# A change to a kernel

A Trainium2 kernel in Tile for eight cores. Each change is traced through the code before it is run; then its result is given, and at the end why.

## The reference

~~~python
import numpy as np
import jax
import jax.numpy as jnp
def _softmax(x, axis=-1):
    return jax.nn.softmax(x, axis=axis)
def _gelu(x):
    return jax.nn.gelu(x, approximate=True)
def _silu(x):
    return jax.nn.silu(x)
def _sigmoid(x):
    return jax.nn.sigmoid(x)
def _layernorm(x, axis=-1, eps=1e-05):
    m = jnp.mean(x, axis=axis, keepdims=True)
    v = jnp.var(x, axis=axis, keepdims=True)
    return (x - m) / jnp.sqrt(v + eps)
def _scatter_add(tgt, idx, src, axis=0):
    return tgt.at[idx].add(src)
def _segment_sum(src, seg, n):
    return jax.ops.segment_sum(src, seg, n)
kernel_name = 'mk_seq_postln_d1_jaxref_r4_92fd38'
def setup_float32(seed: int=0):
    np.random.seed(seed)
    _w = jnp.asarray
    def _L0_attn_setup():
        import jax, jax.numpy as jnp
        import numpy as np
        EMBED_DIM = 256
        PROJ_DIM = 64
        key = jax.random.key(0)
        kx, kq, kk = jax.random.split(key, 3)
        x = jax.random.normal(kx, (8, 1024, EMBED_DIM), dtype=jnp.float32)
        scale = 1.0 / PROJ_DIM ** 0.5
        q_proj = jax.random.normal(kq, (EMBED_DIM, PROJ_DIM), dtype=jnp.float32) * scale
        k_proj = jax.random.normal(kk, (EMBED_DIM, PROJ_DIM), dtype=jnp.float32) * scale
        return {'x': x, 'q_proj': q_proj, 'k_proj': k_proj}
    _L0_attn_in = _L0_attn_setup()
    def _L0_ffn_setup():
        import jax, jax.numpy as jnp
        import numpy as np
        B, S, D, H, E, F, K = (2, 256, 256, 16, 8, 1024, 2)
        EPS = 1e-05
        def _layernorm(x, g, b):
            mu = jnp.mean(x, axis=-1, keepdims=True)
            var = jnp.mean(jnp.square(x - mu), axis=-1, keepdims=True)
            return (x - mu) * jax.lax.rsqrt(var + EPS) * g + b
        key = jax.random.key(0)
        ks = jax.random.split(key, 12)
        w = lambda k, shape: jax.random.normal(k, shape, dtype=jnp.float32) * 0.02
        return {'x': jax.random.normal(ks[0], (B, S, D), dtype=jnp.float32), 'ln1_g': jnp.ones((D,), jnp.float32), 'ln1_b': jnp.zeros((D,), jnp.float32), 'ln2_g': jnp.ones((D,), jnp.float32), 'ln2_b': jnp.zeros((D,), jnp.float32), 'Wq': w(ks[1], (D, D)), 'Wk': w(ks[2], (D, D)), 'Wv': w(ks[3], (D, D)), 'Wo': w(ks[4], (D, D)), 'Wg': w(ks[5], (D, E)), 'W1': w(ks[6], (E, D, F)), 'b1': jnp.zeros((E, F), jnp.float32), 'W2': w(ks[7], (E, F, D)), 'b2': jnp.zeros((E, D), jnp.float32)}
    _L0_ffn_in = _L0_ffn_setup()
    _d = {'L0_attn_x': _L0_attn_in['x'], 'L0_attn_q_proj': _L0_attn_in['q_proj'], 'L0_attn_k_proj': _L0_attn_in['k_proj'], 'L0_ffn_ln1_g': _L0_ffn_in['ln1_g'], 'L0_ffn_ln1_b': _L0_ffn_in['ln1_b'], 'L0_ffn_ln2_g': _L0_ffn_in['ln2_g'], 'L0_ffn_ln2_b': _L0_ffn_in['ln2_b'], 'L0_ffn_Wq': _L0_ffn_in['Wq'], 'L0_ffn_Wk': _L0_ffn_in['Wk'], 'L0_ffn_Wv': _L0_ffn_in['Wv'], 'L0_ffn_Wo': _L0_ffn_in['Wo'], 'L0_ffn_Wg': _L0_ffn_in['Wg'], 'L0_ffn_W1': _L0_ffn_in['W1'], 'L0_ffn_b1': _L0_ffn_in['b1'], 'L0_ffn_W2': _L0_ffn_in['W2'], 'L0_ffn_b2': _L0_ffn_in['b2']}
    _x0 = _d['L0_attn_x']
    _d['L0_attn_x'] = jax.random.normal(jax.random.fold_in(jax.random.key(0), 1), (1, 4096, 256), dtype=_x0.dtype)
    del _x0
    return _d
def reference_float32(L0_attn_x, L0_attn_q_proj, L0_attn_k_proj, L0_ffn_ln1_g, L0_ffn_ln1_b, L0_ffn_ln2_g, L0_ffn_ln2_b, L0_ffn_Wq, L0_ffn_Wk, L0_ffn_Wv, L0_ffn_Wo, L0_ffn_Wg, L0_ffn_W1, L0_ffn_b1, L0_ffn_W2, L0_ffn_b2):
    def _L0_attn_ref(x, q_proj, k_proj):
        import jax, jax.numpy as jnp
        import numpy as np
        EMBED_DIM = 256
        PROJ_DIM = 64
        q_prime = jnp.exp(jnp.einsum('bld,de->ble', x, q_proj))
        k_prime = jnp.exp(jnp.einsum('bld,de->ble', x, k_proj))
        kv = jnp.einsum('ble,bld->bed', k_prime, x)
        num = jnp.einsum('ble,bed->bld', q_prime, kv)
        z = 1.0 / (jnp.sum(q_prime, axis=-1, keepdims=True) + 1e-08)
        return num * z
    def _L0_ffn_ref(x, ln1_g, ln1_b, ln2_g, ln2_b, Wq, Wk, Wv, Wo, Wg, W1, b1, W2, b2):
        import jax, jax.numpy as jnp
        import numpy as np
        B, S, D, H, E, F, K = (2, 256, 256, 16, 8, 1024, 2)
        EPS = 1e-05
        def _layernorm(x, g, b):
            mu = jnp.mean(x, axis=-1, keepdims=True)
            var = jnp.mean(jnp.square(x - mu), axis=-1, keepdims=True)
            return (x - mu) * jax.lax.rsqrt(var + EPS) * g + b
        Bb, Ss, Dd = x.shape
        Dh = Dd // H
        h = _layernorm(x, ln1_g, ln1_b)
        q = (h @ Wq).reshape(Bb, Ss, H, Dh)
        k = (h @ Wk).reshape(Bb, Ss, H, Dh)
        v = (h @ Wv).reshape(Bb, Ss, H, Dh)
        scores = jnp.einsum('bqhd,bkhd->bhqk', q, k) / jnp.sqrt(jnp.float32(Dh))
        attn = jax.nn.softmax(scores, axis=-1)
        ctx = jnp.einsum('bhqk,bkhd->bqhd', attn, v).reshape(Bb, Ss, Dd)
        x = x + ctx @ Wo
        m = _layernorm(x, ln2_g, ln2_b)
        xt = m.reshape(-1, Dd)
        T = xt.shape[0]
        probs = jax.nn.softmax(xt @ Wg, axis=-1)
        wts, idx = jax.lax.top_k(probs, K)
        wts = wts / jnp.sum(wts, axis=-1, keepdims=True)
        h1 = jax.nn.gelu(jnp.einsum('td,edf->etf', xt, W1) + b1[:, None, :])
        ye = jnp.einsum('etf,efd->etd', h1, W2) + b2[:, None, :]
        sel = ye[idx, jnp.arange(T)[:, None], :]
        moe_out = jnp.sum(wts[..., None] * sel, axis=1).reshape(Bb, Ss, Dd)
        return x + moe_out
    x = L0_attn_x
    x = _layernorm(x + _L0_attn_ref(x, L0_attn_q_proj, L0_attn_k_proj), axis=-1)
    x = _layernorm(x + _L0_ffn_ref(x, L0_ffn_ln1_g, L0_ffn_ln1_b, L0_ffn_ln2_g, L0_ffn_ln2_b, L0_ffn_Wq, L0_ffn_Wk, L0_ffn_Wv, L0_ffn_Wo, L0_ffn_Wg, L0_ffn_W1, L0_ffn_b1, L0_ffn_W2, L0_ffn_b2), axis=-1)
    return x
_drawn_inputs = setup_float32
def setup_float32(seed=0):
    import zlib
    import numpy as np
    out = dict(_drawn_inputs(seed))
    spreads = {'L0_ffn_ln1_g': (1.0, 0.6),
     'L0_ffn_ln1_b': (0.0, 0.8),
     'L0_ffn_ln2_g': (1.0, 0.6),
     'L0_ffn_ln2_b': (0.0, 0.409),
     'L0_ffn_b1': (0.0, 0.618),
     'L0_ffn_b2': (0.0, 0.1)}
    factors = {'L0_ffn_Wq': 8.0, 'L0_ffn_Wk': 8.0}
    for name, (base, spread) in spreads.items():
        noise = np.random.default_rng([zlib.crc32(name.encode()), seed]).standard_normal(out[name].shape)
        drawn = base * np.exp(spread * noise) if base else spread * noise
        out[name] = jnp.asarray(drawn.astype(out[name].dtype))
    for name, factor in factors.items():
        out[name] = (out[name] * factor).astype(out[name].dtype)
    return out
def setup_inputs():
    return {k: jnp.asarray(v).astype(jnp.bfloat16) for k, v in setup_float32(0).items()}
def reference(**inputs):
    out = reference_float32(**{k: v.astype(jnp.float32) for k, v in inputs.items()})
    return jax.tree.map(lambda v: v.astype(jnp.bfloat16), out)
~~~

## The kernel

This version passes the check below.

~~~python
import concourse.bass as bass
import concourse.tile as tile
from concourse import mybir
from concourse.masks import make_identity
BF = mybir.dt.bfloat16
F32 = mybir.dt.float32
U32 = mybir.dt.uint32
ACT = mybir.ActivationFunctionType
ALU = mybir.AluOpType
AX = mybir.AxisListType
GROUPS = [list(range(8))]
EPS = 1e-5
NB = 4
NE = 8
SUM_LO = 1e-28
SUM_HI = 1e30
def input_shard_spec():
    return {"L0_attn_x": (None, ("core_a", "core_b", "hbm"), None)}
def kernel(tc, ins, outs):
    nc = tc.nc
    out = outs[0]
    x = ins["L0_attn_x"]
    from contextlib import ExitStack
    with ExitStack() as es:
        const = es.enter_context(tc.sbuf_pool(name="const", bufs=1))
        work = es.enter_context(tc.sbuf_pool(name="work", bufs=2))
        one = es.enter_context(tc.sbuf_pool(name="one", bufs=1))
        pro_cm = tc.sbuf_pool(name="pro", bufs=1)
        pro = pro_cm.__enter__()
        pps = [tc.psum_pool(name="pp", bufs=8)]
        pools = {"pp": pps[0].__enter__()}
        nc.scalar.preload_act_table_set("natural_log_exp_and_others")
        uses = [0]
        def score_tile(shape, dt=F32):
            if "pp" in pools:
                return pools["pp"].tile(shape, dt, name="pp", tag="pp")
            return pools["score"].tile(shape, dt, name="score", tag="score")
        def misc_tile(shape, dt=F32):
            if "pp" in pools:
                return pools["pp"].tile(shape, dt, name="pp", tag="pp")
            uses[0] += 1
            return pools["misc"].tile(shape, dt, name="misc", tag="misc")
        ident = const.tile([128, 128], BF, name="ident")
        make_identity(nc, ident[:])
        xs = pro.tile([128, 4, 256], BF, name="xs")
        nc.sync.dma_start(out=xs[:], in_=x[0, :, :].rearrange("(p t) d -> p t d", t=4))
        wqk = pro.tile([128, 2, 2, 64], BF, name="wqk")
        nc.sync.dma_start(out=wqk[:, 0], in_=ins["L0_attn_k_proj"][:, :].rearrange("(c p) e -> p c e", p=128))
        nc.sync.dma_start(out=wqk[:, 1], in_=ins["L0_attn_q_proj"][:, :].rearrange("(c p) e -> p c e", p=128))
        wraw = pro.tile([128, 2, 2, 256], BF, name="wraw")
        nc.scalar.dma_start(out=wraw[:, 0], in_=ins["L0_ffn_Wq"][:, :].rearrange("(c p) e -> p c e", p=128))
        nc.scalar.dma_start(out=wraw[:, 1], in_=ins["L0_ffn_Wk"][:, :].rearrange("(c p) e -> p c e", p=128))
        rows = const.tile([128, 128], BF, name="rows")
        nc.vector.memset(rows[64:128, :], 0.0)
        nc.sync.dma_start(out=rows[0:64, :], in_=ins["L0_ffn_b1"][:, :].rearrange("e (c p) -> (e c) p", p=128))
        for n, nm in enumerate(["ln1_g", "ln1_b", "ln2_g", "ln2_b"]):
            nc.sync.dma_start(out=rows[64 + 2 * n : 66 + 2 * n, :], in_=ins["L0_ffn_" + nm][:].rearrange("(c p) -> c p", p=128))
        wv = const.tile([128, 2, 256], BF, name="wv")
        nc.sync.dma_start(out=wv[:], in_=ins["L0_ffn_Wv"][:, :].rearrange("(c p) e -> p c e", p=128))
        wo = const.tile([128, 4, 256], BF, name="wo")
        nc.gpsimd.memset(wo[:], 0.0)
        for j in range(4):
            nc.sync.dma_start(
                out=wo[32 * j : 32 * j + 16, :, :], in_=ins["L0_ffn_Wo"][:, :].rearrange("(g j e) d -> j e g d", g=4, j=4)[j]
            )
        wg = const.tile([128, 2, 8], BF, name="wg")
        nc.sync.dma_start(out=wg[:], in_=ins["L0_ffn_Wg"][:, :].rearrange("(c p) e -> p c e", p=128))
        b2 = const.tile([8, 256], BF, name="b2")
        nc.sync.dma_start(out=b2[:], in_=ins["L0_ffn_b2"][:, :])
        w1 = const.tile([128, 8, 2, 1024], BF, name="w1")
        w2 = const.tile([128, 8, 8, 256], BF, name="w2")
        bones = const.tile([128, 4, 32], BF, name="bones")
        nc.vector.memset(bones[:], 0.0)
        for j in range(4):
            nc.vector.memset(bones[32 * j : 32 * j + 32, j, 16:17], 1.0)
        selc = const.tile([128, 4], BF, name="selc")
        for j in range(4):
            nc.vector.tensor_copy(selc[:, j : j + 1], ident[:, 32 * j + 16 : 32 * j + 17])
        onesc = const.tile([128, 1], BF, name="onesc")
        nc.vector.memset(onesc[:], 1.0)
        eps2 = const.tile([128, 1], F32, name="eps2")
        nc.vector.memset(eps2[:], EPS * EPS)
        epsb = const.tile([128, 1], F32, name="epsb")
        nc.vector.memset(epsb[:], EPS)
        kpad = const.tile([128, 2, 2, 4, 4, 32], BF, name="kpad")
        nc.vector.memset(kpad[:], 0.0)
        iota8 = const.tile([128, 8], F32, name="iota8")
        for e in range(NE):
            nc.vector.memset(iota8[:, e : e + 1], float(e))
        order = tc.manual_schedule(engines={mybir.EngineType.PE, mybir.EngineType.Activation})
        order.__enter__()
        bones2 = bones[:].rearrange("p a b -> p (a b)")
        def warm(n, w=512):
            p = (score_tile if "ptl" in pools else misc_tile)([128, 4, 128])
            k = w // 128
            for _ in range(n):
                nc.tensor.matmul(
                    p[:, 0:k, :], lhsT=bones2, rhs=bones2.unsqueeze(1).to_broadcast([128, k, 128]), start=True, stop=True
                )
        warm(5)
        xT = pro.tile([128, 2, 4, 128], BF, name="xT", tag="xT")
        for c in range(2):
            pt = score_tile([128, 4, 128], BF)
            for t in range(4):
                nc.tensor.transpose(pt[:, t, :], xs[:, t, c * 128 : c * 128 + 128], ident[:])
            if c == 0:
                nc.vector.tensor_copy(xT[:, 0], pt[:])
            else:
                nc.scalar.copy(xT[:, 1], pt[:])
        pk = misc_tile([128, 4, 64])
        for t in range(4):
            for c in range(2):
                nc.tensor.matmul(pk[:, t, :], lhsT=xT[:, c, t, :], rhs=wqk[:, 0, c, :], start=c == 0, stop=c == 1)
        kp = pro.tile([128, 4, 64], BF, name="kp", tag="kp")
        nc.scalar.activation(kp[:], pk[:], ACT.Exp)
        pkv = score_tile([64, 256])
        for t in range(4):
            nc.tensor.matmul(pkv[:], lhsT=kp[:, t, :], rhs=xs[:, t, :], start=t == 0, stop=t == 3)
        pq = score_tile([64, 512])
        for c in range(2):
            nc.tensor.matmul(pq[:], lhsT=wqk[:, 1, c, :], rhs=xT[:, c].rearrange("p t k -> p (t k)"), start=c == 0, stop=c == 1)
        kvp = pro.tile([64, 256], BF, name="kvp")
        nc.vector.tensor_copy(kvp[:], pkv[:])
        kva = pro.tile([64, 8, 256], BF, name="kva")
        with tc.collective(replica_groups=GROUPS, shared_outs=[kva[:]], sems=1) as cc:
            cc.remote_dma_broadcast_einops(kva[:], kvp[:], remote_sem=cc.sems[0], repeat="R p f -> S p R f")
            cc.wait_inc(cc.sems[0], 16, acquire=[kva[:]])
        qp = pro.tile([64, 512], BF, name="qp")
        nc.scalar.activation(qp[:], pq[:], ACT.Exp)
        for n in range(2):
            nc.vector.tensor_copy(
                kpad[:, n, :, :, :, 0:16], wraw[:, n].rearrange("p c (g j e) -> p c g j e", g=4, j=4)
            )
        vecs = const.tile([128, 72], F32, name="vecs")
        pv = misc_tile([128, 72], BF)
        nc.tensor.transpose(pv[:], rows[0:72, :], ident[0:72, 0:72])
        nc.vector.tensor_copy(vecs[:], pv[:])
        b1v = vecs[:, 0:64]
        pcm = misc_tile([128, 4])
        nc.tensor.matmul(pcm[:, 0:1], lhsT=bones[:].rearrange("p a b -> p (a b)"), rhs=onesc[:], start=True, stop=True)
        cm = const.tile([128, 1], F32, name="cm")
        nc.vector.tensor_scalar(cm[:], pcm[:, 0:1], 1.0 / 32, None, op0=ALU.mult)
        ncm = const.tile([128, 1], F32, name="ncm")
        nc.vector.tensor_scalar(ncm[:], pcm[:, 0:1], -1.0 / 32, None, op0=ALU.mult)
        pz = misc_tile([128, 4])
        for t in range(4):
            nc.tensor.matmul(pz[:, t : t + 1], lhsT=qp[:, t * 128 : t * 128 + 128], rhs=onesc[0:64, :], start=True, stop=True, skip_group_check=True)
        zr = const.tile([128, 4], F32, name="zr")
        nc.vector.tensor_scalar(zr[:], pz[:], 1e-8, None, op0=ALU.add)
        nc.vector.reciprocal(zr[:], zr[:])
        warm(8, 128)
        pks = misc_tile([64, 256])
        for r in range(8):
            nc.tensor.matmul(pks[:], lhsT=ident[0:64, 0:64], rhs=kva[:, r, :], start=r == 0, stop=r == 7)
        kvs = pro.tile([64, 256], BF, name="kvs")
        nc.vector.tensor_copy(kvs[:], pks[:])
        y = const.tile([128, 4, 256], F32, name="y")
        mv = const.tile([128, 4, 2], F32, name="mv")
        r2 = const.tile([128, 4], F32, name="r2")
        nmr = const.tile([128, 4], F32, name="nmr")
        pns = []
        for u in range(2):
            pn = score_tile([128, 2, 256])
            pns.append(pn)
            for v in range(2):
                t = 2 * u + v
                nc.tensor.matmul(pn[:, v, :], lhsT=qp[:, t * 128 : t * 128 + 128], rhs=kvs[:], start=True, stop=True, skip_group_check=True)
        warm(8)
        hx = pro.tile([128, 4, 256], BF, name="hx")
        hT = const.tile([128, 2, 512], BF, name="hT")
        x1 = y
        for u in range(2):
            for t in (2 * u, 2 * u + 1):
                nc.vector.scalar_tensor_tensor(y[:, t, :], pns[u][:, t - 2 * u, :], zr[:, t : t + 1], xs[:, t, :], op0=ALU.mult, op1=ALU.add)
                st = work.tile([128, 6], F32, name="st")
                nc.vector.bn_stats(st[:], y[:, t, :])
                nc.vector.bn_aggr(mv[:, t, :], st[:])
            sl = slice(2 * u, 2 * u + 2)
            nc.scalar.activation(r2[:, sl], mv[:, sl, 1], ACT.Ln, scale=1.0 + EPS, bias=eps2[:])
            nc.scalar.activation(r2[:, sl], r2[:, sl], ACT.Exp, scale=-0.5)
            if u == 0:
                nc.vector.scalar_tensor_tensor(nmr[:, sl], mv[:, sl, 0], -1.0, r2[:, sl], op0=ALU.mult, op1=ALU.mult)
            for t in (2 * u, 2 * u + 1):
                if u == 0:
                    nc.scalar.activation(hx[:, t, :], y[:, t, :], ACT.Identity, scale=r2[:, t : t + 1], bias=nmr[:, t : t + 1])
                else:
                    nc.vector.tensor_scalar(hx[:, t, :], y[:, t, :], mv[:, t, 0:1], r2[:, t : t + 1], op0=ALU.subtract, op1=ALU.mult)
        for u in range(2):
            ph = score_tile([128, 2, 2, 128], BF)
            for v in range(2):
                for c in range(2):
                    nc.tensor.transpose(ph[:, c, v, :], hx[:, 2 * u + v, c * 128 : c * 128 + 128], ident[:])
                warm(3 if (u, v) == (0, 1) else 2, 256)
            for c in range(2):
                dst = hT[:, c, u * 256 : u * 256 + 256]
                src = ph[:, c].rearrange("p t k -> p (t k)")
                if u == 0:
                    nc.scalar.activation(dst, src, ACT.Identity, scale=vecs[:, 64 + c : 65 + c], bias=vecs[:, 66 + c : 67 + c])
                else:
                    nc.vector.tensor_scalar(dst, src, vecs[:, 64 + c : 65 + c], vecs[:, 66 + c : 67 + c], op0=ALU.mult, op1=ALU.add)
        hall = const.tile([128, 8, 2, 512], BF, name="hall")
        with tc.collective(replica_groups=GROUPS, shared_outs=[hall[:]], sems=1) as cc:
            cc.remote_dma_broadcast_einops(hall[:], hT[:], remote_sem=cc.sems[0], repeat="R p c f -> S p R c f")
            cc.wait_inc(cc.sems[0], 16, acquire=[hall[:]])
        def rstd(dst, var):
            nc.scalar.activation(dst, var, ACT.Ln, bias=epsb[:])
            nc.scalar.activation(dst, dst, ACT.Exp, scale=-0.5)
        KT = const.tile([128, 4, 4096], BF, name="KT")
        V = const.tile([128, 32, 16, 17], BF, name="V")
        nc.gpsimd.memset(V[:, :, :, 16:17], 1.0)
        QT = const.tile([128, 4, 512], BF, name="QT")
        bones2 = bones[:].rearrange("p a b -> p (a b)")
        pid = nc.tensor.partition_id()
        def own(c, o, n):
            return hT[:, c, o : o + n]
        def k_one(s, src, g):
            p = misc_tile([128, 512])
            for c in range(2):
                nc.tensor.matmul(p[:], lhsT=kpad[:, 1, c, g].rearrange("p j e -> p (j e)"), rhs=src(c, 0, 512), start=c == 0, stop=c == 1)
            nc.vector.tensor_scalar(KT[:, g, s * 512 : s * 512 + 512], p[:], cm[:], None, op0=ALU.add)
        def v_proj(s, src, tiles=None):
            for t2 in range(2):
                p = (tiles or misc_tile)([128, 2, 256])
                for u in range(2):
                    t = 2 * t2 + u
                    for c in range(2):
                        nc.tensor.matmul(p[:, u, :], lhsT=src(c, t * 128, 128), rhs=wv[:, c, :], start=c == 0, stop=c == 1)
                nc.vector.tensor_copy(
                    V[:, s * 4 + 2 * t2 : s * 4 + 2 * t2 + 2, :, 0:16], p[:].rearrange("p u (h e) -> p u h e", h=16)
                )
                if t2 == 0:
                    yield
        def kv_other(s):
            slot = (pid + s) & 7
            def src(c, o, n):
                return hall[:, bass.ds(slot, 1), c, o : o + n].rearrange("p a f -> p (a f)")
            for g in range(4):
                k_one(s, src, g)
                yield
            yield from v_proj(s, src)
        I32 = mybir.dt.int32
        def half_bits(dst, src, scale=1.0):
            nc.vector.tensor_scalar(dst.bitcast(I32), src.bitcast(I32), 0.5, 532487669.0, op0=ALU.mult, op1=ALU.add)
        def q_mm(q, g):
            for c in range(2):
                nc.tensor.matmul(q, lhsT=kpad[:, 0, c, g].rearrange("p j e -> p (j e)"), rhs=hT[:, c, :], start=c == 0, stop=c == 1)
        def k_mm(p, g):
            for c in range(2):
                nc.tensor.matmul(p, lhsT=kpad[:, 1, c, g].rearrange("p j e -> p (j e)"), rhs=hT[:, c, :], start=c == 0, stop=c == 1)
        def v_mm(p, t2):
            for u in range(2):
                t = 2 * t2 + u
                for c in range(2):
                    nc.tensor.matmul(
                        p[:, u * 256 : u * 256 + 256], lhsT=hT[:, c, t * 128 : t * 128 + 128], rhs=wv[:, c, :],
                        start=c == 0, stop=c == 1, skip_group_check=True,
                    )
        def q_shift(g, sq, base, p2):
            nc.tensor.matmul(p2, lhsT=bones2, rhs=sq, start=True, stop=True)
            nq = one.tile([128, 512], F32, name="nq", tag="nq")
            half_bits(nq[:], p2)
            nc.vector.scalar_tensor_tensor(QT[:, g, :], nq[:], kap[:, g : g + 1], base, op0=ALU.mult, op1=ALU.add)
        def qk_own(g):
            k_one(0, own, g)
            yield
            q = misc_tile([128, 512])
            q_mm(q[:], g)
            nc.vector.tensor_copy(QT[:, g, :], q[:])
            sq = one.tile([128, 512], BF, name="sq", tag="sq")
            nc.vector.tensor_tensor(sq[:], QT[:, g, :], QT[:, g, :], op=ALU.mult)
            yield
            p2 = misc_tile([128, 512])
            q_shift(g, sq[:], QT[:, g, :], p2[:])
        pk64 = misc_tile([128, 4, 64])
        for g in range(4):
            for c in range(2):
                nc.tensor.matmul(
                    pk64[:, g, :], lhsT=kpad[:, 1, c, g].rearrange("p j e -> p (j e)"), rhs=hT[:, c, 0:64],
                    start=c == 0, stop=c == 1, skip_group_check=True,
                )
        sk64 = pro.tile([128, 4, 64], BF, name="sk64", tag="kp")
        nc.scalar.activation(sk64[:], pk64[:], ACT.Square)
        sqs = pro.tile([128, 2, 512], BF, name="sqs", tag="xT")
        kap = const.tile([128, 4], F32, name="kap")
        qb, kb, vb = [], [], []
        for g in range(2):
            qb.append(misc_tile([128, 512]))
            q_mm(qb[g][:], g)
            nc.scalar.activation(sqs[:, g], qb[g][:], ACT.Square)
            kb.append(misc_tile([128, 512]))
            k_mm(kb[g][:], g)
            nc.scalar.activation(KT[:, g, 0:512], kb[g][:], ACT.Identity, bias=cm[:])
            if g == 0:
                pkn = misc_tile([128, 4, 64])
                nc.tensor.matmul(pkn[:], lhsT=bones2, rhs=sk64[:], start=True, stop=True)
                nc.vector.tensor_reduce(kap[:], pkn[:], axis=AX.X, op=ALU.add)
                half_bits(kap[:], kap[:])
                nc.vector.tensor_scalar(kap[:], kap[:], ncm[:], 2.75 / (1024.0**0.5), op0=ALU.mult, op1=ALU.mult)
        q_shift(0, sqs[:, 0], qb[0][:], misc_tile([128, 512])[:])
        for t2 in range(2):
            p = misc_tile([128, 512])
            v_mm(p[:], t2)
            nc.scalar.copy(V[:, 2 * t2 : 2 * t2 + 2, :, 0:16], p[:].rearrange("p (u h e) -> p u h e", u=2, h=16))
        q_shift(1, sqs[:, 1], qb[1][:], misc_tile([128, 512])[:])
        del pools["pp"]
        pps[0].__exit__(None, None, None)
        pacc = es.enter_context(tc.psum_pool(name="pacc", bufs=1, reuse_waits="tile"))
        pools["misc"] = es.enter_context(tc.psum_pool(name="pms", bufs=1, reuse_waits="tile"))
        psc_cm = tc.psum_pool(name="psc", bufs=2, reuse_waits="tile")
        pools["score"] = psc_cm.__enter__()
        nc.vector.tensor_copy(w1[0:1, :, 0, 0], hall[0:1, :, 0, 0])
        nc.vector.tensor_copy(w2[0:1, :, 0, 0], hall[0:1, :, 0, 0])
        for e in range(NE):
            nc.sync.dma_start(out=w1[:, e], in_=ins["L0_ffn_W1"][e].rearrange("(c p) f -> p c f", p=128))
        for e in range(NE):
            nc.sync.dma_start(out=w2[:, e], in_=ins["L0_ffn_W2"][e].rearrange("(c p) d -> p c d", p=128))
        r1 = const.tile([128, 4], F32, name="r1")
        def finish_x1():
            rstd(r1[:], mv[:, :, 1])
            for t in range(4):
                nc.vector.tensor_scalar(x1[:, t, :], y[:, t, :], mv[:, t, 0:1], r1[:, t : t + 1], op0=ALU.subtract, op1=ALU.mult)
                if t == 1:
                    yield
        pro_cm.__exit__(None, None, None)
        ptp = es.enter_context(tc.sbuf_pool(name="ptp", bufs=4, reuse_waits="tile"))
        fb = es.enter_context(tc.sbuf_pool(name="fb", bufs=1))
        hpp = es.enter_context(tc.sbuf_pool(name="hpp", bufs=1))
        part = const.tile([128, 4, 512], F32, name="part")
        fin = const.tile([128, 4, 256], BF, name="fin")
        xx = const.tile([128, 4, 256], F32, name="xx")
        evs = [hall[:].rearrange("p r c f -> p (r c f)")[:, b * 2048 : b * 2048 + 2048].rearrange("p (r f) -> p r f", r=8) for b in range(NB)]
        acc = pacc.tile([128, 512], F32, name="acc", tag="acc")
        nc.vector.memset(acc[:], 0.0)
        state = {}
        tail = [False]
        heat = [0]
        def bank(shape, dt=F32):
            if tail[0] or not heat[0] or dt != F32:
                return (score_tile(shape, dt) if tail[0] else misc_tile(shape, dt))[:]
            p = misc_tile([128, 512])
            for _ in range(heat[0]):
                nc.tensor.matmul(
                    p[:].rearrange("p (a b) -> p a b", a=4), lhsT=bones2, rhs=bones2.unsqueeze(1).to_broadcast([128, 4, 128]),
                    start=True, stop=True, skip_group_check=True,
                )
            p = p[0 : shape[0], 0 : shape[1] * (shape[2] if len(shape) > 2 else 1)]
            return p if len(shape) == 2 else p.rearrange("p (a b) -> p a b", a=shape[1])
        def ln_stats(src):
            st = work.tile([128, 6], F32, name="st")
            nc.vector.bn_stats(st[:], src)
            m2 = work.tile([128, 2], F32, name="m2")
            nc.vector.bn_aggr(m2[:], st[:])
            return m2
        def ln_apply(dst, src, m2):
            rr = work.tile([128, 1], F32, name="rr")
            rstd(rr[:], m2[:, 1:2])
            nc.vector.tensor_scalar(dst, src, m2[:, 0:1], rr[:], op0=ALU.subtract, op1=ALU.mult)
        hp = hpp.tile([128, 64, 128], BF, name="hp")
        w8s = const.tile([128, NB, 8], F32, name="w8s")
        wTs = const.tile([8, 128], BF, name="wTs")
        bad = const.tile([1, NB], I32, name="bad")
        def one_row(cb, j, sl):
            nc.vector.memset(cb[:], 0.0)
            nc.vector.tensor_copy(cb[32 * j : 32 * j + 32], QT[32 * j : 32 * j + 32, :, sl])
        def shift_to_max(b, cb):
            sl = slice(b * 128, b * 128 + 128)
            pq = score_tile([128, 4, 128])
            for g in range(4):
                for c in range(2):
                    nc.tensor.matmul(
                        pq[:, g, :], lhsT=kpad[:, 0, c, g].rearrange("p j e -> p (j e)"), rhs=hT[:, c, sl],
                        start=c == 0, stop=c == 1, skip_group_check=True,
                    )
            nc.vector.tensor_copy(QT[:, :, sl], pq[:])
            mx = work.tile([128, 16], F32, name="mx", tag="ok")
            nc.vector.memset(mx[:], -3.0e38)
            for j in range(4):
                one_row(cb, j, sl)
                with tc.For_i(0, 8, 1) as seg:
                    for g in range(4):
                        hd = 4 * g + j
                        ps = score_tile([128, 512])
                        nc.tensor.matmul(ps[:], lhsT=cb[:, g, :], rhs=KT[:, g, bass.ds(seg * 512, 512)], start=True, stop=True)
                        t1 = work.tile([128, 1], F32, name="t1", tag="okc")
                        nc.vector.tensor_reduce(t1[:], ps[:], axis=AX.X, op=ALU.max)
                        nc.vector.tensor_tensor(mx[:, hd : hd + 1], mx[:, hd : hd + 1], t1[:], op=ALU.max)
            nm = fb.tile([128, 4, 4, 32], BF, name="nm", tag="p")
            nc.vector.memset(nm[:], 0.0)
            nc.vector.tensor_scalar(nm[:, :, :, 16], mx[:].rearrange("p (g j) -> p g j", g=4), -1.0, None, op0=ALU.mult)
            pt = score_tile([128, 4, 128], BF)
            for g in range(4):
                nc.tensor.transpose(pt[:, g, :], nm[:, g].rearrange("p j e -> p (j e)"), ident[:])
            nc.vector.tensor_tensor(QT[:, :, sl], QT[:, :, sl], pt[:], op=ALU.add)
        def attend_again(b, cb):
            shift_to_max(b, cb)
            sl = slice(b * 128, b * 128 + 128)
            tot = fb.tile([128, 4, 128], F32, name="tot", tag="a")
            nc.vector.memset(tot[:], 0.0)
            for j in (3, 2, 1, 0):
                one_row(cb, j, sl)
                with tc.For_i(0, 32, 1) as kt:
                    ps = score_tile([128, 512])
                    for g in range(4):
                        nc.tensor.matmul(
                            ps[:, g * 128 : g * 128 + 128], lhsT=KT[:, g, bass.ds(kt * 128, 128)],
                            rhs=cb[:, g, :], start=True, stop=True, skip_group_check=True,
                        )
                    P = fb.tile([128, 512], BF, name="P", tag="p")
                    nc.scalar.activation(P[:], ps[:], ACT.Exp, scale=0.25)
                    po = score_tile([128, 4, 128])
                    for g in range(4):
                        nc.tensor.matmul(
                            po[0:17, g, :], lhsT=V[:, bass.ds(kt, 1), 4 * g + j, :].rearrange("p a e -> p (a e)"),
                            rhs=P[:, g * 128 : g * 128 + 128], start=True, stop=True, skip_group_check=True,
                        )
                    nc.vector.tensor_tensor(tot[0:17], tot[0:17], po[0:17], op=ALU.add)
                if j:
                    nc.vector.tensor_copy(tot[32 * j : 32 * j + 17], tot[0:17])
                    nc.vector.memset(tot[0:17], 0.0)
            nc.vector.tensor_copy(cb[:], tot[:])
        def guard(b, last=False):
            v = nc.values_load(bad[0:1, b : b + 1], min_val=0, max_val=1)
            with tc.If(v > 0, preferred_fallthrough_block=False):
                attend_again(b, cbs[b])
                run(chain(b, True))
                run(moe_a(b))
                if last:
                    moe_gelu(b)
                    run(moe_b(b))
        cbs = {}
        half = [False]
        def chain(b, redo=False):
            cb = cbs[b]
            if not tail[0]:
                yield
            pl = bank([128, 16])
            for g in range(4):
                nc.tensor.matmul(pl[:, 4 * g : 4 * g + 4], lhsT=cb[:, g, :], rhs=selc[:], start=True, stop=True, skip_group_check=True)
            rl = work.tile([128, 16], F32, name="rl")
            nc.vector.reciprocal(rl[:], pl)
            if not redo:
                ok = work.tile([128, 16], F32, name="ok", tag="ok")
                nc.vector.tensor_scalar(ok[:], rl[:], 1.0 / SUM_LO, None, op0=ALU.is_le)
                nc.vector.scalar_tensor_tensor(ok[:], rl[:], 1.0 / SUM_HI, ok[:], op0=ALU.is_ge, op1=ALU.mult)
                okc = work.tile([128, 1], F32, name="okc", tag="okc")
                nc.vector.tensor_reduce(okc[:], ok[:], axis=AX.X, op=ALU.add)
                okb = work.tile([128, 1], BF, name="okb")
                nc.vector.tensor_copy(okb[:], okc[:])
            rw = one.tile([128, 16, 32], BF, name="rw", tag="sq")
            nc.vector.tensor_copy(rw[:], rl[:].unsqueeze(2).to_broadcast([128, 16, 32]))
            yield
            pb = bank([128, 4, 128])
            for g in range(4):
                nc.tensor.matmul(
                    pb[:, g, :], lhsT=rw[:, 4 * g : 4 * g + 4, :].rearrange("p j e -> p (j e)"), rhs=ident[:], start=True, stop=True,
                    skip_group_check=True,
                )
            cT = work.tile([128, 512], BF, name="cT")
            nc.vector.tensor_tensor(cT[:].rearrange("p (g q) -> p g q", g=4), cb[:], pb, op=ALU.mult)
            yield
            po2 = bank([128, 260])
            po = po2[:, 0:256]
            if not redo:
                nc.tensor.matmul(po2[0:1, 256:257], lhsT=okb[:], rhs=onesc[:], start=True, stop=True, skip_group_check=True)
            for g in range(4):
                nc.tensor.matmul(po, lhsT=cT[:, g * 128 : g * 128 + 128], rhs=wo[:, g, :], start=g == 0, stop=g == 3, skip_group_check=True)
            x2 = work.tile([128, 256], F32, name="x2")
            nc.vector.tensor_tensor(x2[:], po, x1[:, b, :], op=ALU.add)
            m2 = ln_stats(x2[:])
            if not redo:
                nc.vector.tensor_scalar(bad[:, b : b + 1], po2[0:1, 256:257], 2047.5, None, op0=ALU.is_lt)
            yield
            mh = work.tile([128, 256], BF, name="mh")
            ln_apply(mh[:], x2[:], m2)
            yield
            pT = bank([128, 2, 128], BF)
            for c in range(2):
                nc.tensor.transpose(pT[:, c, :], mh[:, c * 128 : c * 128 + 128], ident[:])
            mT = work.tile([128, 2, 128], BF, name="mT")
            for c in range(2):
                nc.vector.tensor_scalar(mT[:, c, :], pT[:, c, :], vecs[:, 68 + c : 69 + c], vecs[:, 70 + c : 71 + c], op0=ALU.mult, op1=ALU.add)
            nc.vector.tensor_tensor(xx[:, b, :], x2[:], x1[:, b, :], op=ALU.add)
            state[b] = mT
            yield
            pr = bank([128, 8])
            for c in range(2):
                nc.tensor.matmul(pr, lhsT=mT[:, c, :], rhs=wg[:, c, :], start=c == 0, stop=c == 1)
            lg = work.tile([128, 8], F32, name="lg")
            nc.vector.tensor_copy(lg[:], pr)
            m8 = work.tile([128, 8], F32, name="m8")
            nc.vector.max(m8[:], lg[:])
            i8 = work.tile([128, 8], U32, name="i8")
            nc.vector.max_index(i8[:], m8[:], lg[:])
            fi = work.tile([128, 2], F32, name="fi")
            nc.vector.tensor_copy(fi[:], i8[:, 0:2])
            d2 = work.tile([128, 1], F32, name="d2")
            nc.vector.tensor_tensor(d2[:], m8[:, 1:2], m8[:, 0:1], op=ALU.subtract)
            route[b] = (fi, d2)
            if b < NB - 1:
                yield
                second(b)
        def second(b):
            fi, d2 = route[b]
            e2 = work.tile([128, 1], F32, name="e2")
            nc.scalar.activation(e2[:], d2[:], ACT.Exp)
            route[b] = (fi, e2)
        route = {}
        def route_weights(b):
            fi, e2 = route[b]
            wt = work.tile([128, 2], F32, name="wt")
            nc.vector.tensor_scalar(wt[:, 0:1], e2[:], 1.0, None, op0=ALU.add)
            nc.vector.reciprocal(wt[:, 0:1], wt[:, 0:1])
            nc.vector.tensor_tensor(wt[:, 1:2], wt[:, 0:1], e2[:], op=ALU.mult)
            w8 = w8s[:, b, :]
            t8 = work.tile([128, 8], F32, name="t8")
            nc.vector.tensor_scalar(w8, iota8[:], fi[:, 0:1], wt[:, 0:1], op0=ALU.is_equal, op1=ALU.mult)
            nc.vector.tensor_scalar(t8[:], iota8[:], fi[:, 1:2], wt[:, 1:2], op0=ALU.is_equal, op1=ALU.mult)
            nc.vector.tensor_tensor(w8, w8, t8[:], op=ALU.add)
            w8b = work.tile([128, 8], BF, name="w8b")
            nc.vector.tensor_copy(w8b[:], w8)
            return w8b
        def turn(w8b):
            pw = bank([8, 128], BF)
            nc.tensor.transpose(pw, w8b[:], ident[:])
            nc.vector.tensor_copy(wTs[:], pw)
        def moe_a(b):
            mT = state[b]
            def gelu(o, n, src=None):
                dst = hp[:, o : o + n].rearrange("p f t -> p (f t)")
                nc.scalar.activation(dst, dst if src is None else src.rearrange("p f t -> p (f t)"), ACT.Gelu_apprx_tanh)
            late = []
            for k, o in enumerate(range(0, 64, 4)):
                direct = tail[0] and k % 3 == 2
                pu = bank([128, 4, 128])
                for u in range(4):
                    e, fc = divmod(o + u, 8)
                    for c in range(2):
                        nc.tensor.matmul(
                            pu[:, u, :], lhsT=w1[:, e, c, fc * 128 : fc * 128 + 128], rhs=mT[:, c, :], start=c == 0, stop=c == 1 and not direct,
                            skip_group_check=True,
                        )
                    if direct:
                        nc.tensor.matmul(
                            pu[:, u, :], lhsT=rows[:], rhs=ident[:, o + u : o + u + 1].to_broadcast([128, 128]),
                            start=False, stop=True, skip_group_check=True,
                        )
                if not direct:
                    nc.vector.tensor_tensor(
                        hp[:, o : o + 4, :], pu, b1v[:, o : o + 4].unsqueeze(2).to_broadcast([128, 4, 128]), op=ALU.add
                    )
                if tail[0]:
                    late.append((o, pu if direct else None))
                    if len(late) > 1 or k == 15:
                        for lo, lp in late:
                            gelu(lo, 4, lp)
                        late = []
                if k == 4 and b < NB - 1:
                    w8b = route_weights(b)
                yield
            if b < NB - 1:
                turn(w8b)
        def moe_gelu(b):
            if not tail[0]:
                for q in range(4):
                    sl = hp[:, 16 * q : 16 * q + 16].rearrange("p f t -> p (f t)")
                    nc.scalar.activation(sl, sl, ACT.Gelu_apprx_tanh)
            nc.scalar.preload_act_table_set("natural_log_exp_and_others")
        def moe_b(b):
            mo = work.tile([128, 256], F32, name="mo")
            base = xx[:, b, :]
            if b == NB - 1:
                second(b)
                w8b = route_weights(b)
            for e in range(NE):
                if e == (5 if b == NB - 1 else 0):
                    if e:
                        turn(w8b)
                    pd = bank([128, 256])
                    nc.tensor.matmul(pd, lhsT=wTs[:], rhs=b2[:], start=True, stop=True)
                    nc.vector.tensor_tensor(mo[:], pd, base, op=ALU.add)
                    base = mo[:]
                    yield
                pd = bank([128, 256])
                for fc in range(8):
                    nc.tensor.matmul(pd, lhsT=hp[:, e * 8 + fc, :], rhs=w2[:, e, fc, :], start=fc == 0, stop=fc == 7)
                    if fc == 3:
                        half[0] = True
                        yield
                        half[0] = False
                nc.vector.scalar_tensor_tensor(mo[:], pd, w8s[:, b, e : e + 1], base, op0=ALU.mult, op1=ALU.add)
                base = mo[:]
                if e < NE - 1:
                    yield
            m2 = ln_stats(mo[:])
            if b < NB - 1:
                yield
            ln_apply(fin[:, b, :], mo[:], m2)
            if b < NB - 1:
                gather(b)
        def gather(b):
            every = evs[b]
            with tc.collective(replica_groups=GROUPS, shared_outs=[every], sems=1) as cc:
                cc.remote_dma_broadcast_einops(every, fin[:, b, :], remote_sem=cc.sems[0], repeat="R p f -> S p R f")
                cc.wait_inc(cc.sems[0], 16, acquire=[every])
            nc.sync.dma_start(out=out[0].rearrange("(r p t) d -> t p r d", r=8, t=4)[b], in_=every)
        def run(gen, n=None):
            k = 0
            for _ in gen:
                k += 1
                if n is not None and k >= n:
                    return False
            return True
        units0 = [(0, g, kt, j) for g in range(4) for kt in range(4) for j in range(4)]
        units1 = [(1, b, kt, j) for b in range(NB) for kt in range(4, 32) for j in range(4)]
        units = units0 + units1
        chunks = [units[i : i + 3] for i in range(0, len(units), 3)]
        pend = []
        done = []
        filler = []
        kvgen = [None] + [kv_other(s) for s in range(1, 8)]
        kvdone = [True] + [False] * 7
        def need_kv(s):
            if not kvdone[s]:
                run(kvgen[s])
                kvdone[s] = True
        started = set()
        def emit_av(us, PT):
            ph_, b = us[0][1][0:2]
            last = us[-1][1][2:4] == (3 if ph_ == 0 else 31, 3)
            def av(i, kt, j, hd, o, n):
                key = (ph_, b, j)
                nc.tensor.matmul(
                    acc[32 * j : 32 * j + 17, o : o + n],
                    lhsT=V[:, kt, hd, :],
                    rhs=PT[:, i * 512 + o : i * 512 + o + n],
                    start=key not in started,
                    stop=False,
                    skip_group_check=True,
                    tile_position=(0, 32 * j),
                )
                started.add(key)
            if ph_ == 0:
                for i, (_, _, kt, j) in us:
                    av(i, kt, j, 4 * b + j, 0, 512)
                if last:
                    nc.vector.tensor_copy(part[:, b, :], acc[:])
            else:
                for g in range(4):
                    for i, (_, _, kt, j) in us:
                        av(i, kt, j, 4 * g + j, g * 128, 128)
                if last:
                    cb = work.tile([128, 4, 128], BF, name="cb")
                    nc.vector.tensor_tensor(
                        cb[:], acc[:].rearrange("p (g q) -> p g q", g=4), part[:, :, b * 128 : b * 128 + 128], op=ALU.add
                    )
                    cbs[b] = cb
                    done.append(b)
            return last
        qkq = [qk_own(2), qk_own(3), finish_x1()]
        burst = 0
        def fill():
            nonlocal burst
            if not filler:
                return
            kind, g_ = filler[0]
            if side and len(filler) <= 3:
                return
            if kind == "f":
                guard(g_)
                moe_gelu(g_)
                filler.pop(0)
                burst = 2
            elif run(g_, 1):
                filler.pop(0)
        def kv_step():
            for s in range(1, 8):
                if not kvdone[s]:
                    kvdone[s] = run(kvgen[s], 1)
                    return
        side = []
        for ci, ch in enumerate(chunks):
            for (ph_, b, kt, j) in ch:
                if ph_ == 1:
                    need_kv(kt // 4)
                elif b > 1:
                    while len(qkq) > 3 - b + 1:
                        run(qkq.pop(0))
            ps = score_tile([128, 1536])
            for i, (ph_, g, kt, j) in enumerate(ch):
                if ph_ == 0:
                    nc.tensor.matmul(
                        ps[:, i * 512 : i * 512 + 512],
                        lhsT=KT[32 * j : 32 * j + 32, g, kt * 128 : kt * 128 + 128],
                        rhs=QT[32 * j : 32 * j + 32, g, :],
                        start=True,
                        stop=True,
                        tile_position=(32 * j, 0),
                    )
            for g in range(4):
                for i, (ph_, b, kt, j) in enumerate(ch):
                    if ph_ == 1:
                        nc.tensor.matmul(
                            ps[:, i * 512 + g * 128 : i * 512 + g * 128 + 128],
                            lhsT=KT[32 * j : 32 * j + 32, g, kt * 128 : kt * 128 + 128],
                            rhs=QT[32 * j : 32 * j + 32, g, b * 128 : b * 128 + 128],
                            start=True,
                            stop=True,
                            tile_position=(32 * j, 0),
                        )
            n = 512 * len(ch)
            PT = ptp.tile([128, 1536], BF, name="PT")
            nc.scalar.activation(PT[:, 0:n], ps[:, 0:n], ACT.Exp, scale=0.25)
            subs = []
            for i, u in enumerate(ch):
                if subs and subs[-1][-1][1][0:2] == u[0:2]:
                    subs[-1].append((i, u))
                else:
                    subs.append([(i, u)])
            pend.append([(us, PT) for us in subs])
            stop = False
            while len(pend) > 2 and not stop:
                stop = emit_av(*pend[0].pop(0))
                if not pend[0]:
                    pend.pop(0)
            while done:
                b = done.pop(0)
                side.append(chain(b))
                filler += [("g", moe_a(b)), ("f", b), ("g", moe_b(b))]
            if qkq:
                if ci and run(qkq[0], 1):
                    qkq.pop(0)
            elif not all(kvdone):
                kv_step()
            elif burst:
                burst -= 1
                if burst:
                    warm(5)
                else:
                    for _ in range(6):
                        fill()
            else:
                was = uses[0]
                if half[0]:
                    fill()
                elif side:
                    heat[0] = 1
                    if run(side[0], 1):
                        side.pop(0)
                    heat[0] = 0
                    if uses[0] == was:
                        fill()
                else:
                    fill()
                if not side and not filler:
                    warm(2)
        while pend:
            for sub in pend.pop(0):
                emit_av(*sub)
        while len(filler) > 1:
            kind, g_ = filler.pop(0)
            if kind == "f":
                guard(g_)
                moe_gelu(g_)
            else:
                run(g_)
        psc_cm.__exit__(None, None, None)
        tail[0] = pools["ptl"] = True
        pools["score"] = es.enter_context(tc.psum_pool(name="ptl", bufs=6, reuse_waits="tile"))
        b = done.pop(0)
        left = filler[0][1] if filler else iter(())
        for k, _ in enumerate(chain(b)):
            if run(left, 2) and k < 4:
                warm(2)
        run(left)
        run(moe_a(b))
        moe_gelu(b)
        run(moe_b(b))
        guard(b, True)
        order.__exit__(None, None, None)
        gather(b)
~~~

## The check

Each version is built for the chip and then run in the instruction-level simulator with its race detector on. The run must end, and the outputs must be finite and agree with the reference within bounds. A version can fail by a data race, a semaphore race, a deadlock, NaN or inf, wrong values, a read of memory that it has not written, or a refusal by the build. The simulator fills memory that was never written with NaN and refuses most reads of bytes that still belong to an earlier tile. Tile gives a tile its slot at its first write; tiles of one tag take their slots in the order in which the code first writes them, while other ready work may be reordered; a deadlock over slots is found when the kernel is built.

## Change 1, to the kernel above

~~~diff
--- before.py
+++ after.py
@@ -295,7 +295,7 @@
                 nc.tensor.matmul(pkn[:], lhsT=bones2, rhs=sk64[:], start=True, stop=True)
                 nc.vector.tensor_reduce(kap[:], pkn[:], axis=AX.X, op=ALU.add)
                 half_bits(kap[:], kap[:])
-                nc.vector.tensor_scalar(kap[:], kap[:], ncm[:], 2.75 / (1024.0**0.5), op0=ALU.mult, op1=ALU.mult)
+                nc.vector.tensor_scalar(kap[:], kap[:], ncm[:], 400.0 / (1024.0**0.5), op0=ALU.mult, op1=ALU.mult)
         q_shift(0, sqs[:, 0], qb[0][:], misc_tile([128, 512])[:])
         for t2 in range(2):
             p = misc_tile([128, 512])
~~~

### Trace

1. The diff has one hunk. In the `g == 0` branch, the constant of the second `tensor_scalar` on `kap` goes from 2.75/32 = 0.0859 to 400/32 = 12.5. It touches the SBUF tile `kap` [128,4] F32; no pool tag, bank, semaphore, shape or index changes.

2. What does `kap` hold? `bones` has ones in column 32j+16 for rows 32j..32j+31, so `pkn` row 32j+16 holds |k|² for 64 tokens, and other rows hold 0. `half_bits` approximates a square root, giving about 8·rms|k|. `ncm` is -1 on rows 32j+16 and 0 elsewhere. The old value is about -0.69·rms|k|; the new one is -100·rms|k|. The other rows stay 0, since tiny·0 is 0.

3. `q_shift` writes `QT` row 32j+16 = |q|·kap, and `KT` row 32j+16 is 1 through `cm`. With Wq, Wk at spread 0.16 and h of variance near 2.7, a component of q is near 4.2 and |q| near 17. The shift after `scale=0.25` was about -48 and becomes about -7000. The scores span roughly ±70, and bfloat16 holds -28000. Thus `ACT.Exp` gives 0 for practically every key, in both phases.

4. Does this end in zero attention? `acc` and `part` are 0, so `cb` is 0 and `pl` is 0. `nc.vector.reciprocal(rl[:], pl)` gives inf. `rw` is inf, and the product with `ident` contains inf·0, so `pb`, `cT`, `x2`, `mh`, `mT` and `lg` are NaN in the first pass of each block b = 0..3.

5. Is this detected? `ok` is `rl <= 1e28`, which is 0 for inf; the next line gives 1·0 = 0. `okc` is 0, and `po2[0:1, 256:257]` sums the finite `okb` against `onesc`: 0. That column is separate from `po`, and the later `start` clears bits, not data, as the Trainium skill's PSUM page says. Then `bad[:, b]` = (0 < 2047.5) = 1, an int32 inside `values_load`'s 0..1.

6. `guard(b)` now takes its `tc.If`. Does `attend_again` depend on the spoiled shift? `shift_to_max` rewrites `QT[:, :, sl]` from `kpad` and `hT`, so row 16 returns to 0. For j = 0, `one_row` clears `cb` and copies rows 0..31, so K = 128 contracts head 4g only. `seg` 0, 3 and 7 cover keys 0..511, 1536..2047 and 3584..4095. `mx` starts at -3e38, and every column 4g+j is written. `nm` is zeroed before column 16 gets -mx; its transpose is added to `QT`. The rounding of the maximum is common to numerator and sum.

7. In the second loop, j = 3,2,1,0 and kt = 0..31 cover 4096 keys. `tot` is zeroed, rows 0..16 are accumulated, copied to 32j and cleared; j = 0 stays in place. Row 32j+16 is the sum, near 1 or more, and rows 32j+17..31 are 0. `cb` takes `tot`, so `selc` picks finite sums.

8. Can NaN from the first pass survive? `chain(b, True)` rewrites `x2`, `xx[:, b]`, `mT` and `route[b]`; `moe_a` writes every column of `hp` from o = 0 to 60, `w8s` and `wTs`. For b < 3, `moe_b` and `gather` follow the guard. For b = 3, `guard(b, True)` also repeats `moe_gelu` and `moe_b`, with `second` working on the fresh `d2`, and `gather` comes after. No NaN remains in `fin`.

9. Could the taken branch wait for ever or race? The branch was already built with its slots in the passing code, and contains no collective, so cores need not agree. PSUM remains 1 + 1 + 2·3 = 8 banks until the tail. `tot`, `nm`/`P` each use an fb tag with one live holder at a time. Tile generates the waits.

10. The remaining exposure is inf and NaN in the discarded first pass, including `max_index` on NaN. The check requires finite outputs; whether the simulator also stops on intermediates is not settled by the printed lines. The riskiest new use is `reciprocal` of 0, closed for outputs by the recomputation in `guard`. The forecast is a pass by the fallback, with NaN on the way as the main alternative.

Verdict before the run: it passes the check (chance of passing: 57 in 100).

### Result

The version produced NaN or inf.

~~~text
concourse.bass_interp.WorkerFailure: Worker process crashed during simulation: 1 (exit code 1), 2 (exit code 1), 3 (exit code 1), 4 (exit code 1), 5 (exit code 1), 6 (exit code 1), 7 (exit code 1), 8 (exit code 1)
Worker 1 raised bass_rust.NonfiniteError: rl_1987 has 2048 nonfinite elements, 100%
(The other workers' errors are in this exception's `raised`, and on stderr.)
~~~

## Trying a fix

Step 4 found it: zero sums in `pl` make `nc.vector.reciprocal(rl[:], pl)` infinite; `rl_1987` has 2048 = 128·16 nonfinite elements. The first pass needs a finite reciprocal that `guard` still rejects: floor the sum below `SUM_LO`. Step 10 left the stop on intermediates open.

~~~diff
--- before.py
+++ after.py
@@ -438,5 +438,6 @@
                 nc.tensor.matmul(pl[:, 4 * g : 4 * g + 4], lhsT=cb[:, g, :], rhs=selc[:], start=True, stop=True, skip_group_check=True)
             rl = work.tile([128, 16], F32, name="rl")
-            nc.vector.reciprocal(rl[:], pl)
+            nc.vector.tensor_scalar(rl[:], pl, SUM_LO * 0.01, None, op0=ALU.max)
+            nc.vector.reciprocal(rl[:], rl[:])
             if not redo:
                 ok = work.tile([128, 16], F32, name="ok", tag="ok")
~~~

A zero sum becomes 1e-30 and `rl` 1e30, finite in fp32 and bfloat16 but above the 1e28 bound, so `bad` stays 1. `cT` is then 0 and the first pass finite. Recomputed sums near 1 are unaffected. No tile or bank is added. The remaining risk is the fallback itself, now really executed for every block: its values, or a race that the earlier stop hid. Chance of passing: 80 in 100.

The patched version passed the check.

The pass confirms that a finite reciprocal ends the stop and that the outputs agree with 400 kept; it does not print which blocks took the `tc.If`, though the code sends them there. The patched version was not run on a chip. By the code the floor only quiets the check: with or without it `bad` is 1 and `guard` recomputes each block, so the output is the same. It gives up no part of the change and adds one Vector instruction to each pass of `chain`. An infinite `pl` would still make `rl` 0 and inf·0 in `cT`; the floor leaves that side open.

## Why change 1 failed

The deciding rule is the check's own "NaN or inf": it counts a tile on the way, so a value that `guard` would later replace still fails the run. Before the change, the milder shift kept `pl` above zero on these inputs.

On a chip only the checker objects: by the code, inf sets `bad`, and `guard` rewrites the block before `gather`.

The trace in hindsight. Steps 2 to 5 hold. Step 10 then went wrong: it called the stop on intermediates "not settled by the printed lines". The check lists "NaN or inf" as a failure without limiting it to outputs. Step 10 named NaN on the way as the main alternative, but it leaned on the finite outputs and let the recomputation excuse the first pass, so its forecast of a pass was false.

Steps 6 to 8 trace the fallback. The failing run never reached it, nor the NaN that step 4 predicts in `pb` and later tiles, since `rl` stopped the run first. The patched version, with the shift unchanged and a finite first pass, passes, which agrees with their conclusion. One detail of step 8 is wrong: `moe_a` leads to the writes of `w8s` and `wTs` only for b < 3; for b = 3 `moe_b` makes them, and `guard(b, True)` repeats it.

To carry over. When a change scales a softmax shift, check whether the sum can underflow to 0 before the reciprocal that precedes a fallback test. Under this check an inf on the way, like the one in `rl` here, can fail the run even if a later branch would replace it.
